# A change to a kernel

A Trainium2 kernel in raw Bass. Each change is traced through the code before it is run; then its result is given, and at the end why.

## The inputs

The reference program's inputs, by name, type and shape:

~~~text
L0_attn_hidden_states: float32 [1, 1024, 256]
L0_attn_ln1_w: float32 [256]
L0_attn_W_in: float32 [256, 770]
L0_attn_conv_w: float32 [4, 512]
L0_attn_conv_b: float32 [512]
L0_attn_dt_bias: float32 [2]
L0_attn_A_log: float32 [2]
L0_attn_D: float32 [2]
L0_attn_norm_w: float32 [256]
L0_attn_W_out: float32 [256, 256]
L0_attn_ln2_w: float32 [256]
L0_attn_w1: float32 [256, 1024]
L0_attn_w3: float32 [256, 1024]
L0_attn_w2: float32 [1024, 256]
L0_ffn_factors: float32 [8, 256, 256]
L0_ffn_bias: float32 [256]
L1_attn_W_Q: float32 [32, 256, 64]
L1_attn_W_K: float32 [8, 256, 64]
L1_attn_W_V: float32 [8, 256, 64]
L1_attn_W_O: float32 [8, 64, 256]
L1_ffn_gate_w: float32 [8, 256]
L1_ffn_w1: float32 [8, 704, 256]
L1_ffn_w3: float32 [8, 704, 256]
L1_ffn_w2: float32 [8, 256, 704]
~~~

## The kernel

This version passes the check below. Parts that the changes do not touch are left out, as marked.

~~~python
from contextlib import ExitStack
import numpy as np
import concourse.bass as bass
from concourse import mybir
F32 = mybir.dt.float32
F32R = mybir.dt.float32r
BF16 = mybir.dt.bfloat16
I32 = mybir.dt.int32
U32 = mybir.dt.uint32
ALU = mybir.AluOpType
ACT = mybir.ActivationFunctionType
AX_X = mybir.AxisListType.X
P = 128
T = 1024
TT = T // P
D = 256
KD = D // P
GT = 4
GROUPS = TT // GT
GW = GT * P
EPS = 1e-5
H_SSD = 2
N_IN = 770
CONV_BLOCKS = 4
TAPS = 4
FF = 1024
FB = FF // P
RANK = 8
HEADS = 8
DH = 64
QH = 32 // HEADS
QKV = HEADS * DH
QB = QKV // P
E = 8
I = 704
IH = I // 2
IB = (I + P - 1) // P
ILAST = I - (IB - 1) * P
# ... lines 39 to 43 left out
C_LN1, C_NORM, C_LN2, C_CONVW, C_CONVB, C_DTB, C_ALOG, C_D = 0, 2, 4, 6, 22, 26, 28, 30
N_SMALL = 32
C_IDENT, C_LE, C_GT, C_LT, C_ONES, C_NEGS, C_NEGA, C_IOTA = 0, 128, 256, 384, 512, 640, 768, 896
C_TOKEN = C_IOTA + 24
N_CONST = C_TOKEN + TT + 1
def build(nc, x_in, small_in, const_in, w_in, w_out, f_w13, f_w2, factors, ffn_bias, wq, wk, wv, wo,
          gate, m_w1, m_w3, m_w2, m_w2t, out):
    slots_in = nc.dram_tensor("expert_in", [SLOT_TILES * P, SLOT_W], F32, kind="Internal").ap()
    with ExitStack() as ctx:
        def sb(name, cols, dt=F32):
            return ctx.enter_context(nc.sbuf_tensor(name, [P, cols], dt))
        def sem(name):
            return ctx.enter_context(nc.semaphore(name))
        def view(tensor, start, *dims):
            n = int(np.prod(dims))
            a = tensor[:, start:start + n]
            if len(dims) == 2:
                return a.rearrange("p (a b) -> p a b", a=dims[0])
            if len(dims) == 3:
                return a.rearrange("p (a b c) -> p a b c", a=dims[0], b=dims[1])
            return a
        def overlay(name, below, cols):
            with ExitStack() as scope:
                if below:
                    scope.enter_context(nc.sbuf_tensor(name + "_below", [P, below], F32))
                return scope.enter_context(nc.sbuf_tensor(name, [P, cols], F32R))
# ... lines 70 to 76 left out
        hT_lo = view(overlay("hT_lo", WQ_AT + QH * KD * QKV + KD * T, KD * T), 0, KD, T)
        A_AT = WQ_AT + QH * KD * QKV + 2 * KD * T
# ... lines 79 to 88 stand in the diff
        fac_sb = view(early, at, RANK, KD * D); at += RANK * KD * D
        wq_sb = view(early, at, QH, KD * QKV); at += QH * KD * QKV
        zs = view(early, at, KD, T); kv_at = at; at += KD * T
        yg = view(early, at, KD, T); at += KD * T
        xpad = view(early, at, CONV_BLOCKS, T + TAPS - 1)
        at += CONV_BLOCKS * (T + TAPS - 1)
        cv = view(early, at, CONV_BLOCKS, T)
# ... lines 96 to 102 left out
        ew1 = view(early, 0, E, KD * I)
        ew3 = view(early, E * KD * I, E, KD * I)
        at = 0
        fw13 = mid[:, at:at + 2 * KD * FF].rearrange("p (w k n) -> p w k n", w=2, k=KD); at += 2 * KD * FF
        fw2 = view(mid, at, FB, D); at += FB * D
# ... lines 108 to 110 left out
        ramp = view(mid, at, 2, H_SSD * P); at += 4 * P
# ... lines 112 to 116 left out
        assert at <= E * IB * D
        qT = view(mid, 0, QB, T)
# ... lines 119 to 131 stand in the diff
        cst = sb("cst", N_CONST)
        ident, le_m, gt_m, lt_m, ones = (cst[:, c:c + P] for c in (C_IDENT, C_LE, C_GT, C_LT, C_ONES))
        iota = cst[:, C_IOTA:C_IOTA + 24]
        small = sb("small", N_SMALL)
# ... lines 136 to 140 left out
        stats_t = sb("stats", TT * 6); stats = view(stats_t, 0, TT, 6)
        mv_t = sb("mv", TT * 2); mv = view(mv_t, 0, TT, 2)
        veps = sb("veps", TT); rstd = sb("rstd", TT)
        veps2 = sb("veps2", TT); rstd2 = sb("rstd2", TT)
        mhalf = sb("mhalf", TT)
        idle_act = veps2
        pad = sb("pad", SLOT_W)
        dts_t = sb("dts", 10 * TT * H_SSD)
        dts = [view(dts_t, i * TT * H_SSD, TT, H_SSD) for i in range(10)]
# ... lines 150 to 177 left out
        with nc.sbuf_tensor("rows", [P, 2 * TT * D + KD * T + TT * SLOT_W], F32) as rows_t:
            x = view(rows_t, 0, TT, D)
            xn_t = rows_t[:, TT * D:2 * TT * D]
            xn = view(xn_t, 0, TT, D)
# ... lines 182 to 185 left out
        routed_T = view(hT_t, 1536, 2, KD * P)
# ... lines 187 to 197 stand in the diff
        s_fac, s_wq, s_kv, s_wo, s_gate = (sem(n) for n in (
# ... lines 199 to 203 left out
        s_var, s_rstd, s_hh, s_tr, s_hT = (sem(n) for n in (
            "variance", "rstd", "normalised", "transposed", "feature_major"))
        s_var2, s_rstd2 = sem("variance2"), sem("rstd2")
        s_proj, s_evac, s_conv, s_xbc = (sem(n) for n in ("in_proj", "in_evac", "conv_tap", "conv_silu"))
        s_dtp, s_dtv, s_dta = sem("dt_proj"), sem("dt_vector"), sem("dt_scalar")
        s_decp, s_dec, s_dd = sem("decay_sum"), sem("decay_exp"), sem("decay_dt")
        s_ramp, s_front_tr, s_front_seg, s_front_g = (sem(n) for n in (
            "ramp", "chunk_transposed", "segments", "bc_product"))
        s_tok, s_exp, s_mt, s_ce, s_ddx = (sem(n) for n in ("chunk_tokens", "decays", "mt", "ce", "ddx"))
        s_y, s_st, s_state, s_yg, s_sq, s_ss = (sem(n) for n in (
            "y_sum", "state_sum", "state", "y_gated", "y_squared", "square_sum"))
        s_yv, s_yr = sem("y_variance"), sem("y_rstd")
        s_wn = sem("wout_scaled")
        s_mo, s_r2 = sem("mixer_out"), sem("mixer_residual")
# ... lines 218 to 220 left out
        s_fsum, s_wqsum = sem("factors_summed"), sem("wq_summed")
# ... lines 222 to 224 left out
        s_sc, s_max, s_pr, s_pt, s_pT, s_pv = (sem(n) for n in (
# ... lines 226 to 234 left out
        s_ext, s_exT, s_eg, s_eu, s_esg, s_ea = (sem(n) for n in (
            "slot_tile_transposed", "slot_tile_T", "expert_gate", "expert_up", "expert_silu", "expert_act"))
# ... lines 237 to 242 stand in the diff
        s_pwhi, s_pwlo = sem("qkv_w_hi"), sem("qkv_w_lo")
        s_whi = [sem(f"expert_w{w}_hi") for w in (1, 3)]
        s_wlo = [sem(f"expert_w{w}_lo") for w in (1, 3)]
# ... lines 246 to 249 left out
        PARTS = ((0, 0), (0, 1), (1, 0))
# ... lines 251 to 261 left out
        PAIRS = HEADS // 2
# ... lines 263 to 270 left out
        def score_banks(u):
            m, h = divmod(u, 2)
            return 2 * h if m // PAIRS >= GT else 2 * (m % 2) + h
# ... lines 274 to 279 stand in the diff
        def norms_to(ph, g):
            return NORMS.index((ph, g)) + 1
        def mixer_bank(t):
            return ps[:, 3 + t // 2, (t % 2) * D:(t % 2 + 1) * D]
        def mixing_bank(t):
            at = (t % 2) * D
# ... lines 286 to 288 left out
        LAST = TILES_MAX - 1
# ... lines 290 to 298 stand in the diff
            sp.dma_start(fw13, f_w13).then_inc(s_ffnw, 16)
            sp.dma_start(fw2, f_w2.rearrange("(f p) n -> p f n", p=P)).then_inc(s_ffnw, 16)
# ... lines 301 to 303 left out
            for e in range(E):
                sp.dma_start(slots_in[e * T:(e + 1) * T, :].rearrange("(t p) w -> p t w", p=P),
                             pad[:, :].unsqueeze(1).broadcast_to([P, TT, SLOT_W])).then_inc(s_padded, 16)
# ... lines 307 to 359 left out
        def _(pool):
            n_pool = [0]
            def link(ins):
                n_pool[0] += 1
                ins.then_inc(s_pool, 1)
                pool.wait_ge(s_pool, n_pool[0])
# ... lines 366 to 371 left out
            def by_head(a):
                return a.rearrange("p (h l) -> p h l", h=H_SSD)
            def along(a):
                return a.unsqueeze(2).broadcast_to([P, H_SSD, P])
            def rstds(ph, g):
# ... lines 377 to 403 stand in the diff
                if c >= 2:
                    pool.wait_ge(s_y, c - 1)
                    pool.wait_ge(s_st, c - 1)
                if c < TT - 1:
                    nc.gpsimd.tensor_tensor(by_head(ddx[:, b]), tok[:, b, 0:P].unsqueeze(1).broadcast_to([P, H_SSD, P]),
                                            along(dts[2][:, c, :]), ALU.mult).then_inc(s_ddx, 1)
                if c > 0:
# ... lines 411 to 431 stand in the diff
                for t in range(g * GT, (g + 1) * GT):
                    pool.wait_ge(s_hh, GT * (norms_to(PH_FAC, g) - 1) + t % GT + 1)
                    nc.gpsimd.tensor_tensor(x[:, t, :], x[:, t, :], bias_sb[:, :], ALU.add).then_inc(s_xb, 1)
                rstds(PH_ATT, g)
            def split_queries(m):
                i, pair = divmod(m, PAIRS)
# ... lines 438 to 472 left out
            def return_rows(i, b, first=False):
# ... lines 474 to 477 left out
                nc.gpsimd.tensor_tensor(rstd2[:, 0:1], mhalf[:, 0:1], mhalf[:, 0:1], ALU.mult).then_inc(s_idle, 1)
# ... lines 479 to 484 stand in the diff
            with pool.Fori(1, LAST // 2) as j:
# ... lines 486 to 489 left out
        def _(act):
            n_act = [0]
            def link(ins):
                n_act[0] += 1
                ins.then_inc(s_act, 1)
                act.wait_ge(s_act, n_act[0])
            def feature_major(ph, g, scale_col=None):
                act.wait_ge(s_tr, norms_to(ph, g))
                for k in range(KD):
                    dst = (hT_hi if ph in (PH_FFN, PH_ATT) else hT)[:, k, g * GW:(g + 1) * GW]
                    if scale_col is None:
                        last = nc.scalar.copy(dst, ps[:, k, :])
                    else:
                        last = nc.scalar.activation(dst, ps[:, k, :], ACT.Copy,
                                                    scale=small[:, scale_col + k:scale_col + k + 1])
# ... lines 505 to 516 stand in the diff
                bank = ps[:, 2 + q % 4, :]
                if fb < 2:
                    last = nc.scalar.activation(zs[:, fb, g * GW:(g + 1) * GW], bank, ACT.Silu)
                else:
                    c = fb - 2
                    nc.scalar.copy(xpad[:, c, TAPS - 1 + g * GW:TAPS - 1 + (g + 1) * GW], bank)
                    last = nc.scalar.activation(
                        cv[:, c, g * GW:(g + 1) * GW], bank, ACT.Identity,
# ... lines 525 to 547 stand in the diff
                act.wait_ge(s_yg, c + 1)
                if c >= 2:
                    act.wait_ge(s_ss, c - 1)
                nc.scalar.activation(sq[:, c % 2].rearrange("p (h l) -> p h l", h=H_SSD),
                                     yg[:, :, c * P:(c + 1) * P], ACT.Square).then_inc(s_sq, 1)
            def chunk(c):
# ... lines 554 to 556 left out
                    act.wait_ge(s_st, c - 1)
# ... lines 558 to 576 stand in the diff
                act.wait_ge(s_fa, q + 1)
                nc.scalar.copy(ffn_a[0][:, q % FB, :], ffn_act[q % 2]).then_inc(s_ahi, 1)
            for q in range(GROUPS * FB):
                if FB + 2 <= q < FB + 5:
                    if q == FB + 2:
                        act.wait_ge(s_wqsum, 1)
                        act.wait_ge(s_kv, 32)
                        act.wait_ge(s_fsum, 1)
# ... lines 585 to 655 left out
                    attend(2 * m + 1)
# ... lines 657 to 663 stand in the diff
            def expert_y(i, b, first=False):
                act.wait_ge(s_ey, i + 1)
                act.wait_ge(s_now, i + 1)
                if not first:
# ... lines 668 to 675 stand in the diff
                act.wait_ge(s_ext, i + 1)
                nc.scalar.copy(xsT[0][b], ps[:, 7, 0:D].rearrange("p (k t) -> p k t", k=KD)).then_inc(s_xhi, 1)
# ... lines 678 to 684 stand in the diff
                weights_hi(e, 0)
                act.wait_ge(s_eu, i + 1)
# ... lines 687 to 716 left out
        def _(dve):
            n_dve = [0]
            def link(ins):
                n_dve[0] += 1
                ins.then_inc(s_dve, 1)
                dve.wait_ge(s_dve, n_dve[0])
            V = nc.vector
            def variances(ph, src, g, given=0):
                for t in range(g * GT + given, (g + 1) * GT):
                    if ph == PH_FFN:
                        dve.wait_ge(s_r2, t + 1)
                    elif ph == PH_FAC:
                        dve.wait_ge(s_x1, t + 1)
                    elif ph == PH_ATT:
                        dve.wait_ge(s_x2, t + 1)
                    ins = V.bn_stats(stats[:, t, :], src[:, t, :])
                link(ins)
                for t in range(g * GT, (g + 1) * GT):
                    ins = V.bn_aggr(mv[:, t, :], stats[:, t, :])
                link(ins)
                c = slice(g * GT, (g + 1) * GT)
                if ph == PH_FFN:
                    link(V.tensor_tensor(veps2[:, c], mv[:, c, 0], mv[:, c, 0], ALU.mult))
                    V.scalar_tensor_tensor(veps[:, c], mv[:, c, 1], EPS, veps2[:, c], ALU.add,
                                           ALU.add).then_inc(s_var, 1)
                else:
                    V.tensor_scalar(veps[:, c], mv[:, c, 1], EPS, None, ALU.add).then_inc(s_var, 1)
            def normalise(ph, src, g):
                dve.wait_ge(s_rstd, norms_to(ph, g))
                for t in range(g * GT, (g + 1) * GT):
                    if ph > 0:
                        dve.wait_ge(s_tr, norms_to(ph - 1, g))
                    if ph == PH_FFN:
                        V.tensor_scalar(hh[:, t, :], src[:, t, :], rstd[:, t:t + 1], None,
                                        ALU.mult).then_inc(s_hh, 1)
# ... lines 752 to 774 stand in the diff
                V.tensor_copy(neg_s[:, h * P:(h + 1) * P], cst[:, C_NEGS:C_NEGS + P])
            V.tensor_copy(neg_a[:, :], cst[:, C_NEGA:C_NEGA + P]).then_inc(s_cbf, 1)
            dve.wait_ge(s_small, 16)
            dve.wait_ge(s_mixw, 16)
            for k in range(KD):
                V.tensor_scalar(wout_sb[:, k, :], wout_sb[:, k, :], small[:, C_NORM + k:C_NORM + k + 1], None,
# ... lines 781 to 802 stand in the diff
            link(V.tensor_scalar(dts[7], dts[4], -1.0, None, ALU.add))
# ... lines 804 to 810 left out
            V.scalar_tensor_tensor(dts_t[:, 0:16], dts_t[:, 96:112], 0.0, dts_t[:, 144:160], ALU.max,
                                   ALU.add).then_inc(s_dtv, 1)
            dve.wait_ge(s_dtv, 3)
# ... lines 814 to 820 stand in the diff
                b = c % 2
# ... lines 822 to 825 left out
                for h in range(H_SSD):
                    last = V.scalar_tensor_tensor(
# ... lines 828 to 833 stand in the diff
                if c < TT - 1:
# ... lines 835 to 845 left out
                for h in range(H_SSD):
                    ins = V.scalar_tensor_tensor(
                        yg[:, h, c * P:(c + 1) * P], cv[:, 0, c * P:(c + 1) * P], small[:, C_D + h:C_D + h + 1],
                        ps[:, 3 + b, h * P:(h + 1) * P], ALU.mult, ALU.add)
# ... lines 850 to 855 stand in the diff
            def mixer_residual(t):
                dve.wait_ge(s_mo, t - t % 2 + 2)
                V.scalar_tensor_tensor(xn[:, t, :], mixer_bank(t), rstd2[:, t:t + 1], xn[:, t, :],
                                       ALU.mult, ALU.add).then_inc(s_r2, 1)
            def feature_major_lo(ph, g):
                dve.wait_ge(s_hT, norms_to(ph, g))
                c = slice(g * GW, (g + 1) * GW)
                for k in range(KD):
                    hi = hT_hi[:, k, c].bitcast(F32)
                    if ph == PH_FFN:
                        last = V.scalar_tensor_tensor(hT_lo[:, k, c], ps[:, k, :], small[:, C_LN2 + k:C_LN2 + k + 1],
                                                      hi, ALU.mult, ALU.subtract)
# ... lines 868 to 878 stand in the diff
                                ALU.subtract).then_inc(s_pwlo, 1)
            def act_lo(q):
                dve.wait_ge(s_ahi, q + 1)
                V.tensor_tensor(ffn_a[1][:, q % FB, :], ffn_act[q % 2], ffn_a[0][:, q % FB, :].bitcast(F32),
                                ALU.subtract).then_inc(s_alo, 1)
            def swiglu(g):
                for f in range(FB):
# ... lines 886 to 893 left out
                    if f:
# ... lines 895 to 902 stand in the diff
                    dve.wait_ge(s_xr, t + 1)
                    V.tensor_tensor(x[:, t, :], x[:, t, :], ps[:, 6 + t % 2, 0:D], ALU.add).then_inc(s_x1, 1)
            def mixing_residual(tiles):
                for t in tiles:
                    dve.wait_ge(s_mx, t - t % 2 + 2)
                    dve.wait_ge(s_xb, t + 1)
                    V.tensor_tensor(x[:, t, :], x[:, t, :], mixing_bank(t), ALU.add).then_inc(s_x2, 1)
            for t in range(GT):
                mixer_residual(t)
                if t:
# ... lines 913 to 926 stand in the diff
            variances(PH_FAC, x, 0)
# ... lines 928 to 1061 left out
            V.tensor_scalar(eid[:, :], eid_f, float(E - 1), None, ALU.min).then_inc(s_eid, 1)
            link(V.scalar_tensor_tensor(first_tile, eid_f, float(TT), first_tile, ALU.mult, ALU.subtract))
            link(V.tensor_tensor(first_tile, first_tile, iota, ALU.add))
            V.tensor_scalar(region[:, :], first_tile, float(SLOT_TILES - 1), None, ALU.min).then_inc(s_table, 1)
# ... lines 1066 to 1073 stand in the diff
                                ALU.subtract).then_inc(s_exT, 1)
                now = bass.ds(i, 1)
                V.tensor_copy(dest[:, now], xs[:, b, D:D + 1])
                V.tensor_scalar(w_first[:, now], xs[:, b, D + 1:D + 2], eid_f[:, now], xs[:, b, D + 2:D + 3],
                                ALU.is_equal, ALU.mult)
                V.tensor_scalar(w_second[:, now], xs[:, b, D + 1:D + 2], eid_f[:, now], xs[:, b, D + 3:D + 4],
# ... lines 1080 to 1088 stand in the diff
                dve.wait_ge(s_dest, i + 1)
                if not first:
                    dve.wait_ge(s_eys, 16 * (i - 1))
                now = bass.ds(i, 1)
                V.tensor_copy(dest_now[:, b:b + 1], dest[:, now])
# ... lines 1094 to 1101 stand in the diff
            expert_xT(0, 0)
# ... lines 1103 to 1128 left out
        def _(pe):
            mm = nc.tensor.matmul
            def transposes(ph, g):
                before = norms_to(ph, g) - 1
                if before:
                    pe.wait_ge(s_hT, before)
                lo_before = sum(p in (PH_FFN, PH_ATT) for p, _ in NORMS[:before])
                if lo_before:
                    pe.wait_ge(s_hTlo, lo_before)
                for t in range(g * GT, (g + 1) * GT):
                    pe.wait_ge(s_hh, GT * before + t % GT + 1)
                    for k in range(KD):
                        last = nc.tensor.transpose(ps[:, k, (t % GT) * P:(t % GT + 1) * P],
                                                   hh[:, t, k * P:(k + 1) * P], ident)
# ... lines 1143 to 1154 stand in the diff
                            last = mm(ps[:, 6, 64 + H_SSD * t:64 + H_SSD * (t + 1)], hT[:, k, t * P:(t + 1) * P],
                                      win_sb[:, k, 6 * P:], start=(k == 0), stop=(k == KD - 1))
                    last.then_inc(s_dtp, 1)
                if q >= 4:
                    pe.wait_ge(s_evac, q - 3)
                for k in range(KD):
# ... lines 1161 to 1166 stand in the diff
            mm(ps[:, 6, 16:32], ones, da, start=True, stop=True).then_inc(s_decp, 1)
            def front(c):
                cols = slice(c * P, (c + 1) * P)
                if c == 0:
                    pe.wait_ge(s_cbf, 1)
                    pe.wait_ge(s_evac, len(IN_FILLS))
# ... lines 1173 to 1237 left out
            for g in range(GROUPS):
# ... lines 1239 to 1255 left out
                for t in range(g * GT, (g + 1) * GT):
                    if t == TT - 2:
                        mixing(0)
                    if t >= 2:
# ... lines 1260 to 1266 stand in the diff
                        for f in range(FB):
# ... lines 1268 to 1411 left out
            def expert_x(i, b):
                pe.wait_ge(s_xs[b], 8 * (i - b) + 16)
                for k in range(KD):
                    last = nc.tensor.transpose(ps[:, 7, k * P:(k + 1) * P], xs[:, b, k * P:(k + 1) * P], ident)
# ... lines 1416 to 1436 stand in the diff
                pe.wait_ge(s_eaa, i + 1)
                pe.wait_ge(s_ead, i + 1)
                if not first:
# ... lines 1440 to 1447 stand in the diff
            expert_x(0, 0)
            pe.wait_ge(s_exT, 1)
# ... lines 1450 to 1455 stand in the diff
                expert_aT(i, b)
# ... lines 1457 to 1490 left out
    small = np.concatenate(
        [cols(a["L0_attn_ln1_w"], 2), cols(a["L0_attn_norm_w"], 2), cols(a["L0_attn_ln2_w"], 2),
         a["L0_attn_conv_w"].reshape(TAPS, CONV_BLOCKS, P).transpose(2, 1, 0).reshape(P, -1),
         cols(a["L0_attn_conv_b"], CONV_BLOCKS)]
        + [np.broadcast_to(a[n][None, :], (P, H_SSD)) for n in ("L0_attn_dt_bias", "L0_attn_A_log", "L0_attn_D")],
        axis=1)
# ... lines 1497 to 1533 left out
~~~

## The check

Each version is built for the chip and then run in the instruction-level simulator with its race detector on. The run must end, and the outputs must be finite and agree with the reference within bounds. A version can fail by a data race, a semaphore race, a deadlock, NaN or inf, wrong values, a read of memory that it has not written, or a refusal by the build. The simulator fills memory that was never written with NaN and refuses most reads of bytes that still belong to an earlier tile. The race detector takes semaphore waits and drains, with what follows from them, as order. Queue order serves between TensorE's matmuls and transposes, except in the row-tile case below; on another engine it does not order a compute instruction's write after an earlier compute instruction's read, whatever the distance. It also counts as data races, when nothing orders them, two engines on one PSUM bank and 32-partition quadrant, reads included; two matmuls from different row tiles of one tiling mode into one bank and quadrant; and two Pool instructions in which different Q7 cores both read or both write the same 16 partitions, the cores being counted from each operand's start partition. A wait on an engine's compute instruction covers its earlier compute instructions. Most reads of SBUF or PSUM bytes last written under another tensor's name are refused, padding included.

## Change 1, to the kernel above

~~~diff
--- before.py
+++ after.py
@@ -79,10 +79,8 @@
         ffn_a = [view(overlay(name, A_AT + i * FB * GW, FB * GW), 0, FB, GW) for i, name in enumerate(("ffn_a_hi", "ffn_a_lo"))]
         early = sb("early", 2 * E * KD * I)
         k_lo = view(overlay("k_lo", QB * T, QB * T), 0, QB, T)
-        fw13_split = [view(overlay(name, below, 2 * KD * FF), 0, 2 * KD, FF)
-                      for name, below in (("ffn_w_hi", E * IB * D - 2 * KD * FF), ("ffn_w_lo", 0))]
-        fw2_split = [view(overlay(name, below, FB * D), 0, FB, D)
-                     for name, below in (("ffn_w2_hi", 2 * KD * FF + FB * D), ("ffn_w2_lo", 2 * KD * FF))]
+        fw13_lo = view(overlay("ffn_w_lo", 0, 2 * KD * FF), 0, 2 * KD, FF)
+        fw2_lo = view(overlay("ffn_w2_lo", 2 * KD * FF, FB * D), 0, FB, D)
         mid = sb("mid", E * IB * D)
         at = 0
         win_sb = view(early, at, KD, N_IN); at += FAC_AT
@@ -119,13 +117,15 @@
         v_sb = view(mid, 2 * QB * T, TT, QKV)
         ew2 = view(mid, 0, E, IB * D)
         q_hi, q_lo = (view(overlay(name, 5120 + i * QB * P, QB * P), 0, QB, P) for i, name in enumerate(("q_hi", "q_lo")))
+        fw13_split = (view(overlay("ffn_w_hi", 2 * GW, 2 * KD * FF), 0, 2 * KD, FF), fw13_lo)
+        fw2_split = (view(overlay("ffn_w2_hi", 2 * GW + 2 * KD * FF, FB * D), 0, FB, D), fw2_lo)
         work = sb("work", 7 * 1024)
         wo_sb = view(work, 6144, QB, D)
         sgate = [view(work, 0, GW), view(work, GW, GW)]
         at = 0
         xs = view(work, at, 2, SLOT_W); at += 2 * SLOT_W
-        eg = view(work, at, 2, IH); at += I
-        ea = view(work, at, 2, I); at += 2 * I
+        eg = view(work, at, I); at += I
+        ea = view(work, at, 2, IB * P); at += 2 * IB * P
         eaT = view(work, at, 2, IB, P); at += 2 * IB * P
         ey = view(work, at, 2, D); at += 2 * D
         assert at <= 7 * 1024
@@ -187,11 +187,13 @@
         probs = [work[:, b * 1024:(b + 1) * 1024] for b in range(3)] + [hT_t[:, 0:1024]]
         pT = [work[:, 3072:4096], work[:, 4096:5120], xn_t[:, 0:1024], xn_t[:, 1024:2048]]
         split_t = sb("split", 4 * KD * I, F32R)
-        split_w = [[view(split_t, (w * 2 + part) * KD * I, KD, I) for part in range(2)] for w in range(2)]
+        split_w = [view(split_t, part * 2 * KD * I, KD, 2 * I) for part in range(2)]
         xsT_t = sb("xsT", 4 * D, F32R)
         xsT = [[view(xsT_t, (2 * part + b) * D, KD, P) for b in range(2)] for part in range(2)]
         ps = ctx.enter_context(nc.psum_tensor("ps", [P, 8, 512], F32))
-        s_x = [sem(f"x_loaded{g}") for g in range(GROUPS)]
+        up_flat = ps[:, 0:3, :].rearrange("p a b -> p (a b)")
+        gate_cols, lin_cols = up_flat[:, 0:I], up_flat[:, I:2 * I]
+        s_x = [sem(f"x_loaded{h}") for h in range(TT // 2)]
         s_ident = sem("identity_loaded")
         s_small, s_const, s_win, s_mixw, s_ffnw = (sem(n) for n in (
             "small_loaded", "const_loaded", "win_loaded", "wout_loaded", "ffnw_loaded"))
@@ -237,6 +239,7 @@
         s_eat, s_eaa, s_ead, s_ey, s_eyc = (sem(n) for n in (
             "act_transposed", "act_T_scalar", "act_T_vector", "expert_y", "expert_y_copied"))
         s_eys = sem("expert_y_scattered")
+        s_eapad, s_w2pad = sem("expert_act_padding"), sem("expert_w2_padding")
         s_xhi, s_eid = sem("slot_tile_hi"), sem("tile_experts")
         s_hTlo, s_fwhi, s_fwlo = sem("feature_major_lo"), sem("ffn_w_hi"), sem("ffn_w_lo")
         s_ahi, s_alo, s_f2hi, s_f2lo = (sem(n) for n in ("ffn_act_hi", "ffn_act_lo", "ffn_w2_hi", "ffn_w2_lo"))
@@ -274,6 +277,8 @@
         def score_row(u):
             at = score_banks(u)
             return ps[:, at:at + 2, :].rearrange("p a b -> p (a b)")[:, 0:(u // HEADS + 1) * P]
+        def expert_w(e, w):
+            return (ew1, ew3)[w][:, bass.ds(e, 1), :].rearrange("p e (k n) -> p (e k) n", k=KD)
         block = ctx.enter_context(nc.Block())
         PH_MIX, PH_FFN, PH_FAC, PH_ATT, PH_MOE = range(5)
         NORMS = [(PH_MIX, 0), (PH_MIX, 1), (PH_FFN, 0), (PH_FFN, 1), (PH_FAC, 0), (PH_ATT, 0), (PH_FAC, 1), (PH_ATT, 1)]
@@ -290,9 +295,10 @@
         @block.sync
         def _(sp):
             xv = x_in.rearrange("(t p) d -> p t d", p=P)
-            for g in range(GROUPS):
-                sp.dma_start(x[:, g * GT:(g + 1) * GT, :], xv[:, g * GT:(g + 1) * GT, :]).then_inc(s_x[g], 16)
+            for h in range(TT // 2):
+                sp.dma_start(x[:, 2 * h:2 * h + 2, :], xv[:, 2 * h:2 * h + 2, :]).then_inc(s_x[h], 16)
             sp.dma_start(win_sb, w_in.rearrange("(k p) n -> p k n", p=P)).then_inc(s_win, 16)
+            sp.dma_start(cst[:, P:], const_in[:, P:]).then_inc(s_const, 16)
             sp.dma_start(wout_sb, w_out.rearrange("(k p) n -> p k n", p=P)).then_inc(s_mixw, 16)
             sp.dma_start(fac_sb, factors).then_inc(s_fac, 16)
             sp.dma_start(wq_sb, wq).then_inc(s_wq, 16)
@@ -377,27 +383,24 @@
                 pool.wait_ge(s_var, norms_to(ph, g))
                 c = slice(g * GT, (g + 1) * GT)
                 nc.gpsimd.tensor_tensor(rstd[:, c], veps[:, c], mhalf[:, c], ALU.pow).then_inc(s_rstd, 1)
-                if ph == PH_MIX:
-                    pool.wait_ge(s_var2, g + 1)
-                    nc.gpsimd.tensor_tensor(rstd2[:, c], veps2[:, c], mhalf[:, c],
-                                            ALU.pow).then_inc(s_rstd2, 1)
+            for g in range(GROUPS):
+                c = slice(g * GT, (g + 1) * GT)
+                pool.wait_ge(s_var2, g + 1)
+                nc.gpsimd.tensor_tensor(rstd2[:, c], veps2[:, c], mhalf[:, c], ALU.pow).then_inc(s_rstd2, 1)
             for g in range(GROUPS):
                 rstds(PH_MIX, g)
             pool.wait_ge(s_const, 16)
             nc.gpsimd.tensor_copy(pad[:, D:D + 1], cst[:, C_TOKEN + TT:C_TOKEN + TT + 1]).then_inc(s_pad, 1)
-            pool.wait_ge(s_fac, 16)
-            for r in range(1, RANK):
-                link(nc.gpsimd.tensor_tensor(fac_sb[:, 0], fac_sb[:, 0], fac_sb[:, r], ALU.add))
-            nc.gpsimd.tensor_scalar(fac_sb[:, 0], fac_sb[:, 0], float(1.0 / np.sqrt(RANK)), None,
-                                    ALU.mult).then_inc(s_fsum, 1)
+            def decay_ramp(c):
+                if c >= 2:
+                    pool.wait_ge(s_front_seg, c - 1)
+                nc.gpsimd.tensor_tensor(by_head(ramp[:, c % 2]), le_m.unsqueeze(1).broadcast_to([P, H_SSD, P]),
+                                        along(dts[1][:, c, :]), ALU.mult).then_inc(s_ramp, 1)
+            pool.wait_ge(s_dtv, 4)
+            for c in range(2):
+                decay_ramp(c)
             for c in range(TT):
                 b = c % 2
-                if c == 0:
-                    pool.wait_ge(s_dtv, 4)
-                if c >= 2:
-                    pool.wait_ge(s_front_seg, c - 1)
-                nc.gpsimd.tensor_tensor(by_head(ramp[:, b]), le_m.unsqueeze(1).broadcast_to([P, H_SSD, P]),
-                                        along(dts[1][:, c, :]), ALU.mult).then_inc(s_ramp, 1)
                 if c == 0:
                     pool.wait_ge(s_dd, 1)
                 pool.wait_ge(s_tok, c + 1)
@@ -411,21 +414,35 @@
                     pool.wait_ge(s_exp, c + 1)
                     nc.gpsimd.tensor_tensor(by_head(ce[:, b]), cv[:, 2:4, c * P:(c + 1) * P],
                                             by_head(decays[:, b, 2 * P:]), ALU.mult).then_inc(s_ce, 1)
+                if c + 2 < TT:
+                    decay_ramp(c + 2)
             pool.wait_ge(s_yv, 1)
             nc.gpsimd.tensor_tensor(rstd2[:, :], veps2[:, :], mhalf[:, :], ALU.pow).then_inc(s_yr, 1)
             rstds(PH_FFN, 0)
+            rstds(PH_FFN, 1)
             pool.wait_ge(s_f2hi, 1)
-            nc.gpsimd.tensor_tensor(fw2_split[1], fw2, fw2_split[0].bitcast(F32), ALU.subtract).then_inc(s_f2lo, 1)
-            rstds(PH_FFN, 1)
+            for f in range(FB):
+                nc.gpsimd.tensor_tensor(fw2_split[1][:, f], fw2[:, f], fw2_split[0][:, f].bitcast(F32),
+                                        ALU.subtract).then_inc(s_f2lo, 1)
             for t in range(TT):
                 pool.wait_ge(s_r2, t + 1)
                 nc.gpsimd.tensor_tensor(x[:, t, :], x[:, t, :], xn[:, t, :], ALU.add).then_inc(s_xr, 1)
             pool.wait_ge(s_wq, 16)
             for r in range(1, QH):
-                ins = nc.gpsimd.tensor_tensor(wq_sb[:, 0], wq_sb[:, 0], wq_sb[:, r], ALU.add)
+                for a in range(4):
+                    c = slice(a * KD * QKV // 4, (a + 1) * KD * QKV // 4)
+                    ins = nc.gpsimd.tensor_tensor(wq_sb[:, 0, c], wq_sb[:, 0, c], wq_sb[:, r, c], ALU.add)
                 if r < QH - 1:
                     link(ins)
             ins.then_inc(s_wqsum, 1)
+            pool.wait_ge(s_fac, 16)
+            halves = [slice(k * D, (k + 1) * D) for k in range(KD)]
+            for r in range(1, RANK):
+                for c in halves:
+                    ins = nc.gpsimd.tensor_tensor(fac_sb[:, 0, c], fac_sb[:, 0, c], fac_sb[:, r, c], ALU.add)
+                link(ins)
+            nc.gpsimd.tensor_scalar(fac_sb[:, 0], fac_sb[:, 0], float(1.0 / np.sqrt(RANK)), None,
+                                    ALU.mult).then_inc(s_fsum, 1)
             pool.wait_ge(s_gate, 32)
             for g in range(GROUPS):
                 rstds(PH_FAC, g)
@@ -479,6 +496,9 @@
                 nc.gpsimd.indirect_dma_start(
                     out=out, out_offset=bass.IndirectOffsetOnAxis(ap=dest_now[:, b:b + 1], axis=0),
                     in_=ey[:, b], in_offset=None, compute_op=ALU.add).then_inc(s_eys, 16)
+            pool.wait_ge(s_pv, TT * HEADS // 2)
+            nc.gpsimd.memset(mid[ILAST:P, :].rearrange("p (e r) -> p e r", e=E)[:, :, (IB - 1) * D:],
+                             0.0).then_inc(s_w2pad, 1)
             pool.wait_ge(s_out, (TT + 1) * 16)
             return_rows(0, 0, first=True)
             return_rows(1, 1)
@@ -505,12 +525,9 @@
                 last.then_inc(s_hT, 1)
             act.dma_start(cst[:, 0:P], const_in[:, 0:P]).then_inc(s_ident, 16)
             act.dma_start(small[:, :], small_in).then_inc(s_small, 16)
-            act.dma_start(cst[:, P:], const_in[:, P:]).then_inc(s_const, 16)
             act.wait_ge(s_pool0, 2)
             nc.scalar.activation(psums[:, 0:1], mhalf[:, 0:1], ACT.Copy)
             act.wait_ge(s_small, 16)
-            feature_major(PH_MIX, 0, C_LN1)
-            feature_major(PH_MIX, 1, C_LN1)
             def projected(q):
                 g, fb = IN_FILLS[q]
                 act.wait_ge(s_proj, q + 1)
@@ -525,23 +542,31 @@
                         scale=small[:, C_CONVW + 4 * c + 3:C_CONVW + 4 * c + 4],
                         bias=small[:, C_CONVB + c:C_CONVB + c + 1])
                 last.then_inc(s_evac, 1)
-            def convolved(g):
-                for c in range(CONV_BLOCKS):
-                    act.wait_ge(s_conv, g * 12 + 8 + c + 1)
+            def convolved(g, pair):
+                for c in (2 * pair, 2 * pair + 1):
+                    act.wait_ge(s_conv, (g * 2 + pair) * 6 + 4 + c % 2 + 1)
                     a = cv[:, c, g * GW:(g + 1) * GW]
                     nc.scalar.activation(a, a, ACT.Silu).then_inc(s_xbc, 1)
-            for q in range(CONV_BLOCKS):
+            feature_major(PH_MIX, 0, C_LN1)
+            for q in range(2):
+                projected(q)
+            feature_major(PH_MIX, 1, C_LN1)
+            for q in range(2, 4):
                 projected(q)
             act.wait_ge(s_dtv, 1)
             nc.scalar.activation(dts[3], dts[3], ACT.Exp).then_inc(s_dta, 1)
             nc.scalar.activation(ea_log[:, :], small[:, C_ALOG:C_ALOG + H_SSD], ACT.Exp).then_inc(s_dta, 1)
-            for q in range(CONV_BLOCKS, 2 * CONV_BLOCKS):
+            for q in range(4, 6):
                 projected(q)
             act.wait_ge(s_dtv, 2)
             nc.scalar.activation(dts[5], dts[4], ACT.Ln).then_inc(s_dta, 1)
-            convolved(0)
+            for q in range(6, 8):
+                projected(q)
+            for g, pair in ((0, 0), (0, 1), (1, 0)):
+                convolved(g, pair)
             for q in range(2 * CONV_BLOCKS, len(IN_FILLS)):
                 projected(q)
+            convolved(1, 1)
             act.wait_ge(s_decp, 1)
             nc.scalar.activation(dec_t[:, :], ps[:, 6, 0:2 * TT * H_SSD], ACT.Exp).then_inc(s_dec, 1)
             def squares(c):
@@ -558,19 +583,18 @@
                 nc.scalar.copy(tok[:, b], ps[:, 0, 0:2 * P]).then_inc(s_tok, 1)
                 act.wait_ge(s_front_seg, c + 1)
                 nc.scalar.activation(decays[:, b], ps[:, 2, :], ACT.Exp).then_inc(s_exp, 1)
+            w13 = fw13.rearrange("p w k n -> p (w k) n")
+            def ffn_w_hi(f):
+                c = slice(f * P, (f + 1) * P)
+                nc.scalar.copy(fw13_split[0][:, :, c], w13[:, :, c]).then_inc(s_fwhi, 1)
             chunk(0)
-            convolved(1)
+            act.wait_ge(s_ffnw, 32)
+            ffn_w_hi(0)
             for c in range(1, TT):
                 chunk(c)
                 squares(c - 1)
+                ffn_w_hi(c)
             squares(TT - 1)
-            act.wait_ge(s_ffnw, 32)
-            act.wait_ge(s_ss, TT)
-            w13 = fw13.rearrange("p w k n -> p (w k) n")
-            for f in range(FB):
-                c = slice(f * P, (f + 1) * P)
-                nc.scalar.copy(fw13_split[0][:, :, c], w13[:, :, c]).then_inc(s_fwhi, 1)
-            act.wait_ge(s_mo, TT)
             nc.scalar.copy(fw2_split[0], fw2).then_inc(s_f2hi, 1)
             feature_major(PH_FFN, 0, C_LN2)
             def act_hi(q):
@@ -657,7 +681,7 @@
             def expert_silu(i):
                 act.wait_ge(s_eg, i + 1)
                 act.wait_ge(s_ea, i)
-                nc.scalar.activation(eg, ps[:, 0:2, 0:IH], ACT.Silu).then_inc(s_esg, 1)
+                nc.scalar.activation(eg, gate_cols, ACT.Silu).then_inc(s_esg, 1)
             def expert_aT(i, b):
                 act.wait_ge(s_eat, i + 1)
                 nc.scalar.copy(eaT[:, b, 0:4, :].rearrange("p a b -> p (a b)"), ps[:, 4, :]).then_inc(s_eaa, 1)
@@ -668,8 +692,7 @@
                     act.wait_ge(s_eys, 16 * (i - 1))
                 nc.scalar.activation(ey[:, b], ps[:, 6, 0:D], ACT.Copy, scale=w_now[:, b:b + 1]).then_inc(s_eyc, 1)
             def weights_hi(e, w):
-                nc.scalar.copy(split_w[w][0].rearrange("p k n -> p (k n)").unsqueeze(1),
-                               (ew1, ew3)[w][:, bass.ds(e, 1), :]).then_inc(s_whi[w], 1)
+                nc.scalar.copy(split_w[0][:, :, w * I:(w + 1) * I], expert_w(e, w)).then_inc(s_whi[w], 1)
             def expert_of(i):
                 return nc.scalar.value_load(eid[0:1, bass.ds(i, 1)], min_val=0, max_val=E - 1)
             def slot_tile_hi(i, b):
@@ -678,7 +701,7 @@
             def next_weights(i, first=False):
                 if first:
                     act.wait_ge(s_eg, 1)
-                    nc.scalar.activation(eg, ps[:, 0:2, 0:IH], ACT.Silu).then_inc(s_esg, 1)
+                    nc.scalar.activation(eg, gate_cols, ACT.Silu).then_inc(s_esg, 1)
                 else:
                     expert_silu(i)
                 e = expert_of(i + 1)
@@ -752,23 +775,35 @@
                     else:
                         V.tensor_scalar(hh[:, t, :], src[:, t, :], mv[:, t, 0:1], rstd[:, t:t + 1],
                                         ALU.subtract, ALU.mult).then_inc(s_hh, 1)
-            for g in range(GROUPS):
-                dve.wait_ge(s_x[g], 16)
-                variances(PH_MIX, x, g)
-            for g in range(GROUPS):
+            def first_stats(g):
+                for t in range(g * GT, (g + 1) * GT):
+                    if t % 2 == 0:
+                        dve.wait_ge(s_x[t // 2], 16)
+                    ins = V.bn_stats(stats[:, t, :], x[:, t, :])
+                link(ins)
+            def first_variances(g):
+                for t in range(g * GT, (g + 1) * GT):
+                    ins = V.bn_aggr(mv[:, t, :], stats[:, t, :])
+                link(ins)
                 c = slice(g * GT, (g + 1) * GT)
-                dve.wait_ge(s_rstd, g + 1)
-                link(V.tensor_tensor(veps2[:, c], rstd[:, c], rstd[:, c], ALU.mult))
-                link(V.tensor_tensor(veps2[:, c], veps2[:, c], mv[:, c, 1], ALU.mult))
-                V.tensor_scalar(veps2[:, c], veps2[:, c], EPS, None, ALU.add).then_inc(s_var2, 1)
+                V.tensor_scalar(veps2[:, c], mv[:, c, 1], 1.0 + EPS, EPS * EPS, ALU.mult, ALU.add).then_inc(s_var2, 1)
+                V.tensor_scalar(veps[:, c], mv[:, c, 1], EPS, None, ALU.add).then_inc(s_var, 1)
+            def first_normalised(g):
                 dve.wait_ge(s_rstd2, g + 1)
-                link(V.tensor_tensor(rstd2[:, c], rstd2[:, c], rstd[:, c], ALU.mult))
                 for t in range(g * GT, (g + 1) * GT):
                     V.tensor_scalar(hh[:, t, :], x[:, t, :], mv[:, t, 0:1], rstd2[:, t:t + 1],
                                     ALU.subtract, ALU.mult).then_inc(s_hh, 1)
+            first_stats(0)
+            first_variances(0)
+            first_normalised(0)
+            first_stats(1)
+            first_variances(1)
+            first_normalised(1)
+            dve.wait_ge(s_rstd, GROUPS)
             for t in range(TT):
                 V.tensor_scalar(xn[:, t, :], x[:, t, :], mv[:, t, 0:1], rstd[:, t:t + 1],
                                 ALU.subtract, ALU.mult)
+            dve.wait_ge(s_ident, 16)
             dve.wait_ge(s_const, 16)
             V.tensor_copy(ident_b[:, :], ident)
             for h in range(H_SSD):
@@ -781,22 +816,25 @@
                                 ALU.mult).then_inc(s_wn, 1)
             def row(c):
                 return small[:, c:c + H_SSD].unsqueeze(1).broadcast_to([P, TT, H_SSD])
+            def convolve(g, pair):
+                dve.wait_ge(s_evac, g * CONV_BLOCKS + 2 * pair + 2)
+                before = (g * 2 + pair) * 6
+                for k in range(TAPS - 1):
+                    for c in (2 * pair, 2 * pair + 1):
+                        if k:
+                            dve.wait_ge(s_conv, before + 2 * (k - 1) + c % 2 + 1)
+                        a = cv[:, c, g * GW:(g + 1) * GW]
+                        V.scalar_tensor_tensor(a, xpad[:, c, k + g * GW:k + (g + 1) * GW],
+                                               small[:, C_CONVW + 4 * c + k:C_CONVW + 4 * c + k + 1], a,
+                                               ALU.mult, ALU.add).then_inc(s_conv, 1)
+            convolve(0, 0)
+            convolve(0, 1)
             dve.wait_ge(s_dtp, 1)
             link(V.tensor_tensor(dts[6], ps[:, 6, 64:64 + TT * H_SSD].rearrange("p (t h) -> p t h", h=H_SSD),
                                  row(C_DTB), ALU.add))
             V.scalar_tensor_tensor(dts_t[:, 48:64], dts_t[:, 96:112], -1.0, dts_t[:, 96:112], ALU.mult,
                                    ALU.min).then_inc(s_dtv, 1)
-            def convolve(g):
-                dve.wait_ge(s_evac, (g + 1) * CONV_BLOCKS)
-                for k in range(TAPS - 1):
-                    for c in range(CONV_BLOCKS):
-                        if k:
-                            dve.wait_ge(s_conv, (g * (TAPS - 1) + k - 1) * CONV_BLOCKS + c + 1)
-                        a = cv[:, c, g * GW:(g + 1) * GW]
-                        V.scalar_tensor_tensor(a, xpad[:, c, k + g * GW:k + (g + 1) * GW],
-                                               small[:, C_CONVW + 4 * c + k:C_CONVW + 4 * c + k + 1], a,
-                                               ALU.mult, ALU.add).then_inc(s_conv, 1)
-            convolve(0)
+            convolve(1, 0)
             dve.wait_ge(s_dta, 1)
             V.tensor_scalar(dts[4], dts[3], 1.0, None, ALU.add).then_inc(s_dtv, 1)
             dve.wait_ge(s_dtv, 2)
@@ -814,7 +852,7 @@
             link(V.tensor_scalar(ea_log[:, :], ea_log[:, :], -1.0, None, ALU.mult))
             V.tensor_tensor(dts[1], dts[0], ea_log[:, :].unsqueeze(1).broadcast_to([P, TT, H_SSD]),
                             ALU.mult).then_inc(s_dtv, 1)
-            convolve(1)
+            convolve(1, 1)
             dve.wait_ge(s_dec, 1)
             V.tensor_tensor(dts[2], dec[:, 0], dts[0], ALU.mult).then_inc(s_dd, 1)
             def masked(c):
@@ -828,6 +866,11 @@
                         mt[:, b, h * P:(h + 1) * P], ps[:, 1, h * P:(h + 1) * P], dts[0][:, c, h:h + 1],
                         decays[:, b, h * P:(h + 1) * P], ALU.mult, ALU.mult)
                 last.then_inc(s_mt, 1)
+            def ffn_w_lo(f):
+                dve.wait_ge(s_fwhi, f + 1)
+                c = slice(f * P, (f + 1) * P)
+                V.tensor_tensor(fw13_split[1][:, :, c], fw13.rearrange("p w k n -> p (w k) n")[:, :, c],
+                                fw13_split[0][:, :, c].bitcast(F32), ALU.subtract).then_inc(s_fwlo, 1)
             masked(0)
             for c in range(TT):
                 b = c % 2
@@ -850,6 +893,9 @@
                 link(ins)
                 V.tensor_tensor(yg[:, :, c * P:(c + 1) * P], yg[:, :, c * P:(c + 1) * P],
                                 zs[:, :, c * P:(c + 1) * P], ALU.mult).then_inc(s_yg, 1)
+                if c:
+                    ffn_w_lo(c - 1)
+            ffn_w_lo(FB - 1)
             dve.wait_ge(s_ss, TT)
             V.tensor_scalar(veps2[:, :], ps[:, 7, 0:TT], 1.0 / D, EPS, ALU.mult, ALU.add).then_inc(s_yv, 1)
             dve.wait_ge(s_yr, 1)
@@ -868,11 +914,6 @@
                     else:
                         last = V.tensor_tensor(hT_lo[:, k, c], ps[:, k, :], hi, ALU.subtract)
                 last.then_inc(s_hTlo, 1)
-            def ffn_w_lo(f):
-                dve.wait_ge(s_fwhi, f + 1)
-                c = slice(f * P, (f + 1) * P)
-                V.tensor_tensor(fw13_split[1][:, :, c], fw13.rearrange("p w k n -> p (w k) n")[:, :, c],
-                                fw13_split[0][:, :, c].bitcast(F32), ALU.subtract).then_inc(s_fwlo, 1)
             def qkv_w_lo(j):
                 dve.wait_ge(s_pwhi, j + 1)
                 V.tensor_tensor(qkv_w[1][:, j, :], qkv_src[j], qkv_w[0][:, j, :].bitcast(F32),
@@ -895,8 +936,8 @@
                         act_lo(q - 1)
                     if f == FB - 1:
                         act_lo(q)
-                    if g == 0 and f + 2 < FB:
-                        ffn_w_lo(f + 2)
+                    if g == 0 and f == 1:
+                        normalise(PH_FFN, xn, 1)
             def ffn_residual(tiles):
                 for t in tiles:
                     dve.wait_ge(s_fo, t + 1)
@@ -913,14 +954,13 @@
                     dve.wait_ge(s_r2, t)
                     V.bn_stats(stats[:, t - 1, :], xn[:, t - 1, :])
             variances(PH_FFN, xn, 0, given=GT - 1)
-            for t in range(GT, TT):
+            for t in range(GT, TT - 2):
                 mixer_residual(t)
             normalise(PH_FFN, xn, 0)
-            for f in range(2):
-                ffn_w_lo(f)
+            for t in range(TT - 2, TT):
+                mixer_residual(t)
             feature_major_lo(PH_FFN, 0)
             variances(PH_FFN, xn, 1)
-            normalise(PH_FFN, xn, 1)
             swiglu(0)
             feature_major_lo(PH_FFN, 1)
             ffn_residual(range(GT))
@@ -1066,8 +1106,7 @@
             def expert_act(i, b):
                 dve.wait_ge(s_esg, i + 1)
                 dve.wait_ge(s_eu, i + 1)
-                V.tensor_tensor(ea[:, b].rearrange("p (a c) -> p a c", a=2), eg, ps[:, 2:4, 0:IH],
-                                ALU.mult).then_inc(s_ea, 1)
+                V.tensor_tensor(ea[:, b, 0:I], eg, lin_cols, ALU.mult).then_inc(s_ea, 1)
             def expert_xT(i, b):
                 dve.wait_ge(s_xhi, i + 1)
                 V.tensor_tensor(xsT[1][b], ps[:, 7, 0:D].rearrange("p (k t) -> p k t", k=KD), xsT[0][b].bitcast(F32),
@@ -1080,9 +1119,8 @@
                                 ALU.not_equal, ALU.mult).then_inc(s_dest, 1)
             def weights_lo(i, w, e):
                 dve.wait_ge(s_whi[w], i + 1)
-                hi, lo = (a.rearrange("p k n -> p (k n)").unsqueeze(1) for a in split_w[w])
-                V.tensor_tensor(lo, (ew1, ew3)[w][:, bass.ds(e, 1), :], hi.bitcast(F32),
-                                ALU.subtract).then_inc(s_wlo[w], 1)
+                hi, lo = (a[:, :, w * I:(w + 1) * I] for a in split_w)
+                V.tensor_tensor(lo, expert_w(e, w), hi.bitcast(F32), ALU.subtract).then_inc(s_wlo[w], 1)
             def expert_of(i):
                 return nc.vector.value_load(eid[0:1, bass.ds(i, 1)], min_val=0, max_val=E - 1)
             def slot_tails(i, b, first=False):
@@ -1094,8 +1132,9 @@
                 V.tensor_tensor(w_now[:, b:b + 1], w_first[:, now], w_second[:, now], ALU.add).then_inc(s_now, 1)
             def expert_aT(i, b):
                 dve.wait_ge(s_eat, i + 1)
-                V.tensor_copy(eaT[:, b, 4, :], ps[:, 5, 0:P])
-                V.tensor_copy(eaT[0:ILAST, b, 5, :], ps[0:ILAST, 5, P:2 * P]).then_inc(s_ead, 1)
+                V.tensor_copy(eaT[:, b, 4:6, :].rearrange("p a b -> p (a b)"), ps[:, 5, 0:2 * P]).then_inc(s_ead, 1)
+            dve.wait_ge(s_pt, TT * HEADS)
+            V.memset(ea[:, :, I:], 0.0).then_inc(s_eapad, 1)
             dve.wait_ge(s_eid, 1)
             e = expert_of(0)
             weights_lo(0, 0, e)
@@ -1143,12 +1182,12 @@
                 last.then_inc(s_tr, 1)
             pe.wait_ge(s_ident, 16)
             transposes(PH_MIX, 0)
-            transposes(PH_MIX, 1)
-            pe.wait_ge(s_const, 16)
             pe.wait_ge(s_win, 16)
             for q, (g, fb) in enumerate(IN_FILLS):
                 if q < 2 * CONV_BLOCKS and q % CONV_BLOCKS == 0:
                     pe.wait_ge(s_hT, g + 1)
+                if q == 2:
+                    transposes(PH_MIX, 1)
                 if q == CONV_BLOCKS:
                     for t in range(TT):
                         for k in range(KD):
@@ -1161,6 +1200,7 @@
                     last = mm(ps[:, 2 + q % 4, :], win_sb[:, k, fb * P:(fb + 1) * P],
                               hT[:, k, g * GW:(g + 1) * GW], start=(k == 0), stop=(k == KD - 1))
                 last.then_inc(s_proj, 1)
+            pe.wait_ge(s_const, 16)
             pe.wait_ge(s_dtv, 4)
             da = dts_t[:, 16:32]
             mm(ps[:, 6, 0:16], gt_m, da, start=True, stop=True)
@@ -1260,7 +1300,7 @@
                         pe.wait_ge(s_x1, t - 1)
                     if t % GT == 0:
                         pe.wait_ge(s_ahi, (g + 1) * FB)
-                        pe.wait_ge(s_f2lo, 1)
+                        pe.wait_ge(s_f2lo, FB)
                     for part, (pw, pa) in enumerate(W_PARTS):
                         if t % GT == 0 and pa:
                             pe.wait_ge(s_alo, (g + 1) * FB)
@@ -1416,21 +1456,21 @@
                 last.then_inc(s_ext, 1)
             def expert_up(i, b):
                 pe.wait_ge(s_exT, i + 1)
-                for w, done in enumerate((s_eg, s_eu)):
-                    pe.wait_ge(s_wlo[w], i + 1)
-                    for a in range(2):
-                        for k in range(KD):
-                            for px, pw in PARTS:
-                                last = mm(ps[:, 2 * w + a, 0:IH], xsT[px][b][:, k, :],
-                                          split_w[w][pw][:, k, a * IH:(a + 1) * IH],
-                                          start=(k == 0 and px == pw), stop=(k == KD - 1 and px == 1))
-                    last.then_inc(done, 1)
+                for a in range(3):
+                    if a < 2:
+                        pe.wait_ge(s_wlo[a], i + 1)
+                    c0, c1 = a * 512, min((a + 1) * 512, 2 * I)
+                    for k in range(KD):
+                        for px, pw in PARTS:
+                            last = mm(up_flat[:, c0:c1], xsT[px][b][:, k, :], split_w[pw][:, k, c0:c1],
+                                      start=(k == 0 and px == pw), stop=(k == KD - 1 and px == 1))
+                    if a:
+                        last.then_inc((s_eg, s_eu)[a - 1], 1)
             def expert_aT(i, b):
                 pe.wait_ge(s_ea, i + 1)
                 for c in range(IB):
-                    w = min(P, I - c * P)
-                    last = nc.tensor.transpose(ps[0:w, 4 + c // 4, (c % 4) * P:(c % 4 + 1) * P],
-                                               ea[:, b, c * P:c * P + w], ident)
+                    last = nc.tensor.transpose(ps[:, 4 + c // 4, (c % 4) * P:(c % 4 + 1) * P],
+                                               ea[:, b, c * P:(c + 1) * P], ident)
                 last.then_inc(s_eat, 1)
             def expert_down(i, b, first=False):
                 e = nc.tensor.value_load(eid[0:1, bass.ds(i, 1)], min_val=0, max_val=E - 1)
@@ -1440,8 +1480,7 @@
                     pe.wait_ge(s_eyc, i)
                 we = ew2[:, bass.ds(e, 1), :].rearrange("p e (c n) -> p (e c) n", c=IB)
                 for c in range(IB):
-                    w = min(P, I - c * P)
-                    last = mm(ps[:, 6, 0:D], eaT[0:w, b, c, :], we[0:w, c, :], start=(c == 0), stop=(c == IB - 1))
+                    last = mm(ps[:, 6, 0:D], eaT[:, b, c, :], we[:, c, :], start=(c == 0), stop=(c == IB - 1))
                 last.then_inc(s_ey, 1)
             pe.wait_ge(s_e13, 2 * E * 16)
             pe.wait_ge(s_table, 1)
@@ -1450,6 +1489,8 @@
             expert_x(1, 1)
             expert_up(0, 0)
             pe.wait_ge(s_e2, (E + 1) * 16)
+            pe.wait_ge(s_w2pad, 1)
+            pe.wait_ge(s_eapad, 1)
             def body(i, b, first=False):
                 pe.wait_ge(s_exT, i + 2)
                 expert_x(i + 2, b)
~~~

### Trace

1. The diff, in order.
- `fw13_split`/`fw2_split`: lo parts stay on `mid`, hi parts move to `work`.
- `eg` flattens, `ea` widens to IB*P = 768 per buffer.
- `split_w` becomes [part][KD, 2I]; `up_flat` spans PSUM banks 0 to 2; `s_x` has four semaphores.
- New `s_eapad`, `s_w2pad`, `expert_w`; the const DMA moves to SP.
- Pool: `rstd2` before `rstd`, earlier ramps, later factor sum, split f2 lo, a `mid` memset.
- ACT: projections, `convolved` by pairs, weight splitting inside the chunk loop; s_ss and s_mo waits dropped.
- DVE: first norm rewritten, `convolve` by pairs, `ffn_w_lo` in the chunk loop, `normalise(PH_FFN, xn, 1)` inside `swiglu(0)`.
- PE: MIX 1 transposes at q == 2, three-bank expert up, full-width expert transpose and down.

2. First norm. Old: rstd = (v+e)^-1/2 and rstd2 = rstd/sqrt(v*rstd^2+e). This is 1/sqrt(v+e(v+e)) = 1/sqrt(v(1+e)+e^2), which is `1.0 + EPS, EPS * EPS`. Pool waits s_var2 1, then 2, then does both `rstds(PH_MIX, g)`. DVE needs only s_rstd2 1 to get past group 0, then emits s_var2 2, and only then waits s_rstd 2. No cycle. `link` orders mv before its use. s_x[0..3] cover tile pairs.

3. Constants. Does `ident_b` still read loaded bytes? `dve.wait_ge(s_ident, 16)` is added, and s_const is waited on. PE now waits s_const just before the `gt_m` matmul. The projections before it use `win_sb` and `hT`. Closed.

4. Front of the mixer. PE: MIX 0 transposes, q 0 and 1, MIX 1 transposes (waits s_hT 1 and s_hh 5 to 8), q 2 and 3, then s_hT 2 at q = 4. ACT: `feature_major` 0, q 0 and 1, `feature_major` 1, q 2 and 3. Transposes use banks 0 and 1, fills banks 2 to 5. No cycle.

5. Convolution counts. DVE emits six increments per call in the order (0,0),(0,1),(1,0),(1,1). `before = (g * 2 + pair) * 6`; for (1,0), k = 2, c = 1 the wait is 12+2+1+1 = 16, the k = 1, c = 1 increment. ACT waits 12+4+1+1 = 18 for c = 1, the last tap. Group 0 reads xpad up to column 2+512 = 514 exclusive, within its own 515.
Cycle? `convolve(1, 0)` waits s_evac 6. ACT does q 4 and 5 before its s_dtv 2 wait, so 6 arrives. `convolve(1, 1)` waits 8, given after the Ln. Closed.

6. Pool ramps. `decay_ramp(c + 2)` waits s_front_seg c+1, the last reader of that slot. At c = 0 this needs segments 0, hence ramp 0, already issued. At c = 5 it writes ramp 7 and there are no more. The factor sum is now after wq; ACT waits for both before it copies the summed wq, and none of Pool's prior waits depends on ACT's q = FB+2.

7. Weight splits. `work` is 7168 columns: sgate 0..1024, hi 1024..5120, w2 hi 5120..7168. In-place lo: DVE `ffn_w_lo(f)` waits s_fwhi f+1, so ACT has read those columns of `fw13`; each f touches separate columns. At c DVE splits c-1: f = 0..6 in the loop, 7 afterwards. ACT makes hi(c-1) after `squares(c - 2)`, already satisfied by DVE's yg(c-2). No cycle. Pool lo gives FB increments and PE waits FB.
Dropped s_ss/s_mo waits: hi no longer lies on `mid`'s scratch. `hT_lo` overlays yg, but DVE reaches `feature_major_lo` after `mixer_residual(6)` waits s_mo 8.
Overlap question: `wo_sb` is 6144..7168, inside w2 hi. Its DMA and the wait before it are left out, so this stays open. Any scratch in `work` would also be in left-out lines. Later probs, pT and q_hi bytes are written after attention inputs that follow FFN matmuls on PE.

8. FFN order. Residuals 6 and 7 read bank 6 after `normalise(PH_FFN, xn, 0)`. Transposes write banks 0 and 1; the printed down path uses 6 and 7 only after `s_ahi`, hence after DVE's swiglu. The up banks are left out. `normalise(PH_FFN, xn, 1)` at f = 1 needs s_rstd 4; Pool does `rstds(PH_FFN, 1)` straight after group 0, fed by `variances(PH_FFN, xn, 1)` before `swiglu(0)`. PE's place for FFN 1 transposes is left out; a cycle needs them before group 0's second up block.

9. Expert up. Banks: a = 0 columns 0..512, a = 1 512..1024, a = 2 1024..1408. Gate is 0..704, so s_eg after a = 1 covers it. Each a is one bank and one accumulation group, with one start at k = 0, (0,0): the Trainium skill's PSUM page has that flag clear the bits of the whole bank, and here it only meets its own group.
Does ACT's silu collide? It reads banks 0 and 1 while PE writes bank 2; different banks are clean on that page. DVE reads `lin_cols` in banks 1 and 2 after s_esg and s_eu.
Are weights overwritten too soon? a = 0 and 1 hold every reader of columns 0..704, done by s_eg; then `weights_hi(e, 0)` runs. a = 2 reads 1024..1408, protected until s_eu. a = 0 needs only w = 0; a = 1 waits s_wlo[1].
Next tile: bank 0 is rewritten after s_wlo[0], which follows silu on ACT. Banks 1 and 2 follow s_wlo[1]; that this comes after `expert_act` on DVE is in left-out lines, the ordering banks 2 and 3 needed before.

10. Padding. `ea[:, b]` has 768 columns; 704..768 are set by the DVE memset, s_eapad, and PE waits before `expert_aT`. Total in `work`: 2*SLOT_W + 704 + 1536 + 1536 + 512, bounded by the assert. Readers of probs there are done by s_pt 64, if it counts one per head and tile; that increment is left out.
`mid[64:128]` at the last 256 columns of each expert: Pool memset after s_pv 32, PE waits s_w2pad. Both operand halves are zero, so rows 64..127 contribute 0.
Pool cores: this memset starts at partition 64, so cores differ from full-height ones. Of the earlier writes to these bytes, that of fw2 lo is ordered through s_f2lo, PE and s_pv. Later return rows use values that follow `expert_down`, itself after s_w2pad. The ew2 loads are left out; `(E + 1) * 16` fits full blocks plus a tail on 64 partitions.

11. Operand legality. `gate_cols` and `lin_cols` are one partition run with a contiguous free dimension; the DVE product has only one PSUM input. The eaT copy is [128, 256] from bank 5 to [128, 256]. Pool touches SBUF only. `expert_w` gives [P, KD, I] to match each split half. Closed.

12. Weighing. No printed line shows a fault. The riskiest access is PE's bank 1 shared by gate and linear columns, closed by `pe.wait_ge(s_wlo[a], i + 1)` together with s_eg after a = 1. Open are `wo_sb` under w2 hi (a data race if loaded early) and the left-out PE order. The forecast is a pass.

Verdict before the run: it passes the check (chance of passing: 69 in 100).

### Result

The version passed the check. It also gave the right result on a Trainium2 chip.

## Why change 1 passed

A near version failed with a data race:

~~~text
RaceCondition: Single-core race (core 0)
READ(cst) without proper synchronization with prior op WRITE(cst) that updates identity_loaded to 16, but this READ only waited on identity_loaded >= 0. The prior op is SDMA packets on HWDGE queue of Activation (qActDynamicHW) engines 0,1,2,3,4,5,6,7,8,9,10,11,12,13,14,15 (#0 on engine 0).
Prior Instruction I-678 : ACT DMACopy out=[dt.float32@cst_set:[[929, 128], [1, 128]]] in=[dt.float32@const_in_set:[[929, 128], [1, 128]]] queue=qActDynamicHW mode=Copy oob_is_err=True cce_op=AluOpType.bypass single_packet=False ant_dge_precooked=True  update:S[identity_loaded]+=16
[cut]
~~~

From that version to this one:

~~~diff
--- before.py
+++ after.py
@@ -804,4 +804,5 @@
                 V.tensor_scalar(xn[:, t, :], x[:, t, :], mv[:, t, 0:1], rstd[:, t:t + 1],
                                 ALU.subtract, ALU.mult)
+            dve.wait_ge(s_ident, 16)
             dve.wait_ge(s_const, 16)
             V.tensor_copy(ident_b[:, :], ident)
~~~

`ident` is `cst[:, 0:P]`, and it has its own load: `act.dma_start(cst[:, 0:P], const_in[:, 0:P]).then_inc(s_ident, 16)`. The rest of `cst` comes by another DMA on `s_const`. Before the change both stood on the ACT queue, identity first, and DVE waited only for `s_const`. By the Trainium skill's DMA page a DMA's increment on an SDMA engine lands after every earlier write from that engine. Both loads span 128 partitions and so use 16 engines, so a full `s_const` covered the identity too.

The change moves the second load to SP. ACT and SP issue independently, so `s_const` at 16 no longer shows that the identity load was even issued earlier. DVE has no other route to that fact: `first_normalised` waits on `s_rstd2`, not on PE's transposes, which wait for `s_ident`. The added `dve.wait_ge(s_ident, 16)` before `V.tensor_copy(ident_b[:, :], ident)` restores the order.

The near version lacks only that line. Its message names the ACT write of 128 columns of `cst` and a read that waited on `identity_loaded >= 0`. The part shown does not name the reader; the `ident_b` copy is the likely one, since the added wait is what cures it. The near version on a chip: not run.

The trace in hindsight. Step 3 decided it: it asks whether `ident_b` still reads loaded bytes and closes on the added `s_ident` wait. It does not say why the move of the other load to SP makes that wait necessary. Step 7 (the load of `wo_sb` under the w2 hi part), step 8 (where PE does the second FFN transposes), step 9 (the order of `expert_act` and the second `weights_lo`) and step 10 (the `s_pt` increments, the `ew2` loads) rest on left-out lines. Step 12 still names bank 1 as closed, on the order that step 9 left to those lines. The pass settles these doubts for the checker, and the right result on the chip fits.

To carry over. When one of two loads into a tensor moves to another issuing engine's queue, find each reader of the other load's bytes that waited only for the later load's semaphore, and check that it is now ordered after the other load as well.
